# Extra Vector-engine copies into a new SBUF buffer inside the main loop over batch halves

A Trainium2 kernel in raw Bass, reviewed for correctness before it was run.

## The reference

~~~python
import numpy as np
import jax
import jax.numpy as jnp
def _softmax(x, axis=-1):
    return jax.nn.softmax(x, axis=axis)
def _gelu(x):
    return jax.nn.gelu(x, approximate=True)
def _silu(x):
    return jax.nn.silu(x)
def _sigmoid(x):
    return jax.nn.sigmoid(x)
def _layernorm(x, axis=-1, eps=1e-05):
    m = jnp.mean(x, axis=axis, keepdims=True)
    v = jnp.var(x, axis=axis, keepdims=True)
    return (x - m) / jnp.sqrt(v + eps)
def _scatter_add(tgt, idx, src, axis=0):
    return tgt.at[idx].add(src)
def _segment_sum(src, seg, n):
    return jax.ops.segment_sum(src, seg, n)
kernel_name = 'mk_dlrm_tower_d1_rec_r8_0af57e'
def setup_inputs(seed: int=0):
    np.random.seed(seed)
    _w = jnp.asarray
    def _rec_inputs():
        import jax
        import jax.numpy as jnp
        _tk = jax.random.key(seed)
        ids = jnp.stack([jax.random.randint(jax.random.fold_in(_tk, 200 + f), (2048,), 0, v, jnp.int32) for f, v in enumerate([1000, 12500, 1250, 125000, 1000, 12500, 1250, 1250, 1000, 12500, 12500, 12500, 1000, 1250, 1000, 1000, 12500, 12500, 1250, 12500, 1250, 1250, 1250, 1000, 1250, 1250, 1000])], axis=1)
        tbl_0 = 0.05 * jax.random.normal(jax.random.fold_in(_tk, 500 + 0), (1000, 128), jnp.float32)
        tbl_1 = 0.05 * jax.random.normal(jax.random.fold_in(_tk, 500 + 1), (12500, 128), jnp.float32)
        tbl_2 = 0.05 * jax.random.normal(jax.random.fold_in(_tk, 500 + 2), (1250, 128), jnp.float32)
        tbl_3 = 0.05 * jax.random.normal(jax.random.fold_in(_tk, 500 + 3), (125000, 128), jnp.float32)
        tbl_4 = 0.05 * jax.random.normal(jax.random.fold_in(_tk, 500 + 4), (1000, 128), jnp.float32)
        tbl_5 = 0.05 * jax.random.normal(jax.random.fold_in(_tk, 500 + 5), (12500, 128), jnp.float32)
        tbl_6 = 0.05 * jax.random.normal(jax.random.fold_in(_tk, 500 + 6), (1250, 128), jnp.float32)
        tbl_7 = 0.05 * jax.random.normal(jax.random.fold_in(_tk, 500 + 7), (1250, 128), jnp.float32)
        tbl_8 = 0.05 * jax.random.normal(jax.random.fold_in(_tk, 500 + 8), (1000, 128), jnp.float32)
        tbl_9 = 0.05 * jax.random.normal(jax.random.fold_in(_tk, 500 + 9), (12500, 128), jnp.float32)
        tbl_10 = 0.05 * jax.random.normal(jax.random.fold_in(_tk, 500 + 10), (12500, 128), jnp.float32)
        tbl_11 = 0.05 * jax.random.normal(jax.random.fold_in(_tk, 500 + 11), (12500, 128), jnp.float32)
        tbl_12 = 0.05 * jax.random.normal(jax.random.fold_in(_tk, 500 + 12), (1000, 128), jnp.float32)
        tbl_13 = 0.05 * jax.random.normal(jax.random.fold_in(_tk, 500 + 13), (1250, 128), jnp.float32)
        tbl_14 = 0.05 * jax.random.normal(jax.random.fold_in(_tk, 500 + 14), (1000, 128), jnp.float32)
        tbl_15 = 0.05 * jax.random.normal(jax.random.fold_in(_tk, 500 + 15), (1000, 128), jnp.float32)
        tbl_16 = 0.05 * jax.random.normal(jax.random.fold_in(_tk, 500 + 16), (12500, 128), jnp.float32)
        tbl_17 = 0.05 * jax.random.normal(jax.random.fold_in(_tk, 500 + 17), (12500, 128), jnp.float32)
        tbl_18 = 0.05 * jax.random.normal(jax.random.fold_in(_tk, 500 + 18), (1250, 128), jnp.float32)
        tbl_19 = 0.05 * jax.random.normal(jax.random.fold_in(_tk, 500 + 19), (12500, 128), jnp.float32)
        tbl_20 = 0.05 * jax.random.normal(jax.random.fold_in(_tk, 500 + 20), (1250, 128), jnp.float32)
        tbl_21 = 0.05 * jax.random.normal(jax.random.fold_in(_tk, 500 + 21), (1250, 128), jnp.float32)
        tbl_22 = 0.05 * jax.random.normal(jax.random.fold_in(_tk, 500 + 22), (1250, 128), jnp.float32)
        tbl_23 = 0.05 * jax.random.normal(jax.random.fold_in(_tk, 500 + 23), (1000, 128), jnp.float32)
        tbl_24 = 0.05 * jax.random.normal(jax.random.fold_in(_tk, 500 + 24), (1250, 128), jnp.float32)
        tbl_25 = 0.05 * jax.random.normal(jax.random.fold_in(_tk, 500 + 25), (1250, 128), jnp.float32)
        tbl_26 = 0.05 * jax.random.normal(jax.random.fold_in(_tk, 500 + 26), (1000, 128), jnp.float32)
        _rk = jax.random.fold_in(_tk, 7)
        r_bottom_mlp_out = 4.13588e-05 + 0.999923 * jax.random.normal(jax.random.fold_in(_rk, 101), (2048, 128), jnp.float32)
        W_top1 = 0.0405887 * jax.random.normal(jax.random.fold_in(_tk, 801), (607, 512), jnp.float32)
        W_top2 = 0.0441942 * jax.random.normal(jax.random.fold_in(_tk, 802), (512, 256), jnp.float32)
        W_top3 = 0.0625 * jax.random.normal(jax.random.fold_in(_tk, 803), (256, 1), jnp.float32)
        b_top1 = jnp.zeros((512,), jnp.float32)
        b_top2 = jnp.zeros((256,), jnp.float32)
        return (r_bottom_mlp_out, ids, tbl_0, tbl_1, tbl_2, tbl_3, tbl_4, tbl_5, tbl_6, tbl_7, tbl_8, tbl_9, tbl_10, tbl_11, tbl_12, tbl_13, tbl_14, tbl_15, tbl_16, tbl_17, tbl_18, tbl_19, tbl_20, tbl_21, tbl_22, tbl_23, tbl_24, tbl_25, tbl_26, W_top1, b_top1, W_top2, b_top2, W_top3)
    r_bottom_mlp_out, ids, tbl_0, tbl_1, tbl_2, tbl_3, tbl_4, tbl_5, tbl_6, tbl_7, tbl_8, tbl_9, tbl_10, tbl_11, tbl_12, tbl_13, tbl_14, tbl_15, tbl_16, tbl_17, tbl_18, tbl_19, tbl_20, tbl_21, tbl_22, tbl_23, tbl_24, tbl_25, tbl_26, W_top1, b_top1, W_top2, b_top2, W_top3 = _rec_inputs()
    def _L0_rec_setup():
        import jax, jax.numpy as jnp
        import numpy as np
        NUM_FEATURES = 27
        def _tril_indices(F):
            idx = []
            for i in range(F):
                for j in range(i):
                    idx.append(i * F + j)
            return np.asarray(idx, dtype=np.int32)
        TRIL_IDX = _tril_indices(NUM_FEATURES)
        key = jax.random.key(seed)
        k1, k2 = jax.random.split(key)
        B, F, D = (8192, NUM_FEATURES, 128)
        features = jax.random.normal(k1, (B, F, D), dtype=jnp.float32)
        bottom_mlp_out = jax.random.normal(k2, (B, D), dtype=jnp.float32)
        return {'features': features, 'bottom_mlp_out': bottom_mlp_out}
    _L0_rec_all = _L0_rec_setup()
    _L0_rec_in = {k: v for k, v in _L0_rec_all.items() if k in ()}
    del _L0_rec_all
    return {'r_bottom_mlp_out': r_bottom_mlp_out, 'ids': ids, 'tbl_0': tbl_0, 'tbl_1': tbl_1, 'tbl_2': tbl_2, 'tbl_3': tbl_3, 'tbl_4': tbl_4, 'tbl_5': tbl_5, 'tbl_6': tbl_6, 'tbl_7': tbl_7, 'tbl_8': tbl_8, 'tbl_9': tbl_9, 'tbl_10': tbl_10, 'tbl_11': tbl_11, 'tbl_12': tbl_12, 'tbl_13': tbl_13, 'tbl_14': tbl_14, 'tbl_15': tbl_15, 'tbl_16': tbl_16, 'tbl_17': tbl_17, 'tbl_18': tbl_18, 'tbl_19': tbl_19, 'tbl_20': tbl_20, 'tbl_21': tbl_21, 'tbl_22': tbl_22, 'tbl_23': tbl_23, 'tbl_24': tbl_24, 'tbl_25': tbl_25, 'tbl_26': tbl_26, 'W_top1': W_top1, 'b_top1': b_top1, 'W_top2': W_top2, 'b_top2': b_top2, 'W_top3': W_top3}
def reference(r_bottom_mlp_out, ids, tbl_0, tbl_1, tbl_2, tbl_3, tbl_4, tbl_5, tbl_6, tbl_7, tbl_8, tbl_9, tbl_10, tbl_11, tbl_12, tbl_13, tbl_14, tbl_15, tbl_16, tbl_17, tbl_18, tbl_19, tbl_20, tbl_21, tbl_22, tbl_23, tbl_24, tbl_25, tbl_26, W_top1, b_top1, W_top2, b_top2, W_top3):
    import jax
    import jax.numpy as jnp
    def _L0_rec_ref(features, bottom_mlp_out):
        import jax, jax.numpy as jnp
        import numpy as np
        NUM_FEATURES = 27
        def _tril_indices(F):
            idx = []
            for i in range(F):
                for j in range(i):
                    idx.append(i * F + j)
            return np.asarray(idx, dtype=np.int32)
        TRIL_IDX = _tril_indices(NUM_FEATURES)
        B = features.shape[0]
        F = features.shape[1]
        interactions = jnp.einsum('bfd,bgd->bfg', features, features)
        interactions = interactions.reshape(B, F * F)
        x = interactions[:, TRIL_IDX]
        return jnp.concatenate([bottom_mlp_out, x], axis=1)
    e = jnp.stack([tbl_0[ids[:, 0]], tbl_1[ids[:, 1]], tbl_2[ids[:, 2]], tbl_3[ids[:, 3]], tbl_4[ids[:, 4]], tbl_5[ids[:, 5]], tbl_6[ids[:, 6]], tbl_7[ids[:, 7]], tbl_8[ids[:, 8]], tbl_9[ids[:, 9]], tbl_10[ids[:, 10]], tbl_11[ids[:, 11]], tbl_12[ids[:, 12]], tbl_13[ids[:, 13]], tbl_14[ids[:, 14]], tbl_15[ids[:, 15]], tbl_16[ids[:, 16]], tbl_17[ids[:, 17]], tbl_18[ids[:, 18]], tbl_19[ids[:, 19]], tbl_20[ids[:, 20]], tbl_21[ids[:, 21]], tbl_22[ids[:, 22]], tbl_23[ids[:, 23]], tbl_24[ids[:, 24]], tbl_25[ids[:, 25]], tbl_26[ids[:, 26]]], axis=1)
    z = _L0_rec_ref(e, r_bottom_mlp_out)
    z = z.reshape(z.shape[0], -1)
    h = jnp.concatenate([z, r_bottom_mlp_out], axis=1)
    h = jnp.maximum(h @ W_top1 + b_top1, 0.0)
    h = jnp.maximum(h @ W_top2 + b_top2, 0.0)
    y = h @ W_top3
    return y
_drawn_inputs = setup_inputs
def setup_inputs(seed=0):
    import zlib
    import numpy as np
    out = dict(_drawn_inputs(seed))
    spreads = {'b_top1': (0.0, 0.1), 'b_top2': (0.0, 0.1)}
    factors = {'tbl_0': 4.814,
     'tbl_1': 5.115,
     'tbl_2': 4.435,
     'tbl_3': 4.078,
     'tbl_4': 4.742,
     'tbl_5': 4.479,
     'tbl_6': 4.946,
     'tbl_7': 4.196,
     'tbl_8': 4.596,
     'tbl_9': 4.935,
     'tbl_10': 4.397,
     'tbl_11': 4.657,
     'tbl_12': 4.541,
     'tbl_13': 4.353,
     'tbl_14': 4.649,
     'tbl_15': 4.95,
     'tbl_16': 4.77,
     'tbl_17': 4.954,
     'tbl_18': 4.184,
     'tbl_19': 4.291,
     'tbl_20': 4.373,
     'tbl_21': 4.833,
     'tbl_22': 4.613,
     'tbl_23': 4.921,
     'tbl_24': 4.393,
     'tbl_25': 4.892,
     'tbl_26': 4.622}
    for name, (base, spread) in spreads.items():
        noise = np.random.default_rng([zlib.crc32(name.encode()), seed]).standard_normal(out[name].shape)
        drawn = base * np.exp(spread * noise) if base else spread * noise
        out[name] = jnp.asarray(drawn.astype(out[name].dtype))
    for name, factor in factors.items():
        out[name] = (out[name] * factor).astype(out[name].dtype)
    return out
~~~

## The kernel before

This version passed the check below.

~~~python
import concourse.bass as bass
from concourse import mybir
from contextlib import ExitStack
B = 2048
F = 27
D = 128
VOCAB = [1000, 12500, 1250, 125000, 1000, 12500, 1250, 1250, 1000, 12500, 12500, 12500, 1000, 1250,
         1000, 1000, 12500, 12500, 1250, 12500, 1250, 1250, 1250, 1000, 1250, 1250, 1000]
N1, N2 = 512, 256
PAIRS = F * (F - 1) // 2
ROWS = 125
SMALLEST = [f for f in range(F) if VOCAB[f] == 8 * ROWS]
NEXT = [f for f in range(F) if VOCAB[f] == 10 * ROWS]
HOT_TABLES = SMALLEST[:4] + NEXT[:1] + SMALLEST[4:6] + NEXT[1:2] + SMALLEST[6:]
HOT = len(HOT_TABLES)
GATHERED_TABLES = [f for f in range(F) if f not in HOT_TABLES]
GATHERED = len(GATHERED_TABLES)
ORDER = HOT_TABLES + GATHERED_TABLES
CHUNKS = [VOCAB[f] // ROWS for f in HOT_TABLES]
HALF = 128
HALVES = B // HALF
TILE = 2 * HALF
WINDOW = 4
WIDE = WINDOW * HALF
OWN = [[(0, 1)], [(2, 3), (4,)], [(5, 6), (7,)], [(8, 9)]]
PARTS = 2
MASKS = 5
SLOTS = 2
STAGES = 3
PAD = 32
PACK = 2
GRAM_ROWS = (PACK - 1) * PAD + F - 1
COLUMNS = 64
STRIPS = 128 // COLUMNS
STRIP = 16
SET = STRIPS * STRIP
SETS = HALF // SET
X_CHUNKS = 3
WEIGHT_LOADS = 6 + X_CHUNKS
SPLIT = 112
Y_COLUMNS = 32
Y_STRIPS = 128 // Y_COLUMNS
def spread(count, most):
    n = -(-count // most)
    sizes = [count // n + (i < count % n) for i in range(n)]
    return [(sum(sizes[:i]), size) for i, size in enumerate(sizes)]
GROUPS = spread(GATHERED, 4)
NG = len(GROUPS)
RING = 2 * NG
BLOCKS = [(F - X_CHUNKS - 3 * r, F - 1 - 3 * r) for r in range(-(-(F - 1) // X_CHUNKS))]
BLOCK_ROW = [sum(n for _, n in BLOCKS[:r]) for r in range(len(BLOCKS))]
X_ROWS = [sum(n for i, n in BLOCKS if i + c > 0) for c in range(X_CHUNKS)]
assert max(X_ROWS) <= 128
LAST = HALVES - 1
TILES = HALVES // 2
UNITS = TILES + 1
BANKS = 3
def used(n, b):
    return (n - b + BANKS - 1) // BANKS
LOOKUPS = [(ks, 0, m + 1) for m in range(WINDOW) for ks in OWN[m] if len(ks) == 2]
FRONT = len(LOOKUPS)
AFTER = []
for h in range(LAST):
    AFTER.append([len(LOOKUPS) + i for i in range(len(OWN[h % WINDOW]))])
    LOOKUPS += [(ks, h + 1, min(WINDOW, LAST - h)) for ks in OWN[h % WINDOW]]
ENTRIES = [CHUNKS[ks[0]] * len(ks) // 2 for ks, _, _ in LOOKUPS]
def entries_to(n):
    return sum(ENTRIES[:n])
def owner(entry):
    return max(n for n in range(len(LOOKUPS)) if entries_to(n) <= entry)
def lookup_fills(n):
    return [("lookup", n, k) for k in LOOKUPS[n][0]]
LATE = {ks[0]: m for m in range(WINDOW) for ks in OWN[m] if len(ks) == 1}
SPLITS = [k for k in range(HOT) if k not in LATE] + list(LATE)
EXTRA = [[k for k, m in LATE.items() if h <= m] for h in range(max(LATE.values()) + 1)]
EXTRA_IDS = [(h, k) for h, ks in enumerate(EXTRA) for k in ks]
def groups_of(h):
    return range(NG + (h < len(EXTRA)))
FRONT_ORDER = [("lookup", 0), ("lookup", 1), ("transpose", 0, 0), ("transpose", 0, 1), ("lookup", 2),
               ("transpose", 0, 2), ("transpose", 0, 3), ("transpose", 0, 4), ("transpose", 0, 5), ("lookup", 3)]
assert FRONT == 4 and NG == 5
FILLS = []
for what in FRONT_ORDER:
    FILLS += lookup_fills(what[1]) if what[0] == "lookup" else [what]
FRONT_FILLS = len(FILLS)
for h in range(HALVES):
    if h > 0:
        FILLS += [("transpose", h, g) for g in groups_of(h)]
    if h < LAST:
        for n in AFTER[h]:
            FILLS += lookup_fills(n)
NUMBER = {what: n for n, what in enumerate(FILLS)}
def transpose_fill(h, g):
    return NUMBER["transpose", h, g]
def lookup_fill(n, k):
    return NUMBER["lookup", n, k]
def on_scalar(fill):
    return fill < FRONT_FILLS or fill % 2 == 1
def unit_columns(u):
    if u < TILES - 1:
        return u % 2, 0, TILE
    return (TILES - 1) % 2, (u - TILES + 1) * HALF, HALF
def build(nc, tables, idx_d, hot_ids_d, bottom_d, w1_d, wa_d, wb_d, b1_d, w2_d, b2_d, w3_d, ident_d, rowid_d, out_d):
    fp32, i32 = mybir.dt.float32, mybir.dt.int32
    f32r = mybir.dt.float32r
    ALU = mybir.AluOpType
    ACT = mybir.ActivationFunctionType
    ctx = ExitStack()
    with ctx:
        def sb(name, shape, dt):
            return ctx.enter_context(nc.sbuf_tensor(name, shape, dt))
        def ps(name, shape):
            return ctx.enter_context(nc.psum_tensor(name, shape, fp32))
        def sem(name):
            return ctx.enter_context(nc.semaphore(name))
        idx = sb("idx", [128, HALVES * GATHERED + len(EXTRA_IDS)], i32)
        rows = sb("rows", [128, 2, GATHERED * D], fp32)
        eT = sb("eT", [128, HALF, PAD], fp32)
        eH = sb("eH", [128, HOT, WIDE], fp32)
        pairs = sb("pairs", [128, (F - 1) * HALF], fp32)
        x = sb("x", [128, 2, 2, X_CHUNKS * HALF], fp32)
        bottom = sb("bottom", [128, 2, TILE], fp32)
        parts = [sb(f"parts{k}", [128, PARTS, CHUNKS[k] * D], f32r) for k in range(HOT)]
        mask = sb("mask", [128, MASKS, 2 * WIDE], f32r)
        hot_i = sb("hot_i", [128, SLOTS, 2 * WIDE], i32)
        rowid = sb("rowid", [128, 8 + 10], fp32)
        ident = sb("ident", [128, 128], fp32)
        w1 = sb("w1", [128, X_CHUNKS + 1, N1], fp32)
        w2 = sb("w2", [128, N1 // 128, N2], fp32)
        w3 = sb("w3", [128, N2 // 128, Y_COLUMNS], fp32)
        b1 = sb("b1", [128, N1 // 128], fp32)
        b2 = sb("b2", [128, N2 // 128], fp32)
        h1 = sb("h1", [128, N1 // 128, TILE], fp32)
        wb = h1[:, 0:N1 // TILE, :].rearrange("p m s -> p (m s)")
        h2 = sb("h2", [128, N2 // 128, TILE], fp32)
        y = sb("y", [128, TILE // Y_STRIPS], fp32)
        col_bank = [ps(f"col_bank{b}", [128, 512]) for b in range(BANKS)]
        gram_bank = [ps(f"gram_bank{b}", [128, STRIP // PACK, 32 * PACK]) for b in range(BANKS)]
        mlp_bank = [ps(f"mlp_bank{b}", [128, 2, TILE]) for b in range(2)]
        extra_gathered = [sem(f"extra_gathered{h}") for h in range(len(EXTRA))]
        idx_loaded = sem("idx_loaded")
        gathered = [sem(f"gathered{s}") for s in range(RING)]
        rowid_loaded = sem("rowid_loaded")
        ident_loaded = sem("ident_loaded")
        weights_loaded = sem("weights_loaded")
        w1_summed = sem("w1_summed")
        pads_cleared = sem("pads_cleared")
        table_loaded = [sem(f"table_loaded{s}") for s in range(STAGES)]
        high_made = sem("high_made")
        low_made = sem("low_made")
        hot_ids_loaded = [sem(f"hot_ids_loaded{s}") for s in range(SLOTS)]
        masks_made = sem("masks_made")
        masks_used = sem("masks_used")
        col_full = [sem(f"col_full{b}") for b in range(BANKS)]
        col_copied = [sem(f"col_copied{b}") for b in range(BANKS)]
        hot_copied = sem("hot_copied")
        gram_full = [sem(f"gram_full{b}") for b in range(BANKS)]
        gram_copied = [sem(f"gram_copied{b}") for b in range(BANKS)]
        x_loaded = [sem(f"x_loaded{p}") for p in range(2)]
        last_x_loaded = sem("last_x_loaded")
        bottom_loaded = [sem(f"bottom_loaded{p}") for p in range(2)]
        l1_full = sem("l1_full")
        h1_made = sem("h1_made")
        l2_full = sem("l2_full")
        h2_made = sem("h2_made")
        l3_full = sem("l3_full")
        y_made = sem("y_made")
        y_stored = sem("y_stored")
        def rows_of(h, g):
            first, size = GROUPS[g]
            return rows[:, h % 2, first * D:(first + size) * D]
        def stage_of(k):
            at = SPLITS.index(k) % STAGES * 8 * D
            return pairs[:, at:at + CHUNKS[k] * D]
        def extra_row(h, k):
            at = (h % 2 * len(LATE) + list(LATE).index(k)) * D
            return h1[:, 2:4, :].rearrange("p m s -> p (m s)")[:, at:at + D]
        def row_of(k, c):
            at = c if CHUNKS[k] == 8 else 8 + c
            return rowid[0:ROWS, at:at + 1]
        def gathered_count(h, g):
            n = h * NG + g
            return 16 * sum(GROUPS[k % NG][1] for k in range(n % RING, n + 1, RING))
        def transposed(h, g):
            n = transpose_fill(h, g)
            if g == NG:
                ks = EXTRA[h]
                step = ks[1] - ks[0] if len(ks) == 2 else 1
                return eT[:, :, ks[0]:ks[-1] + 1:step], \
                    col_bank[n % BANKS][:, 0:len(ks) * HALF].rearrange("p (f s) -> p s f", s=HALF)
            return eT[:, :, HOT + GROUPS[g][0]:HOT + GROUPS[g][0] + GROUPS[g][1]], \
                col_bank[n % BANKS][:, 0:GROUPS[g][1] * HALF].rearrange("p (f s) -> p s f", s=HALF)
        def looked_up(n, k):
            _, _, wide = LOOKUPS[n]
            first = (WINDOW - wide) * HALF if n < FRONT else 0
            return eH[:, k, first:first + wide * HALF], col_bank[lookup_fill(n, k) % BANKS][:, 0:wide * HALF]
        def pairs_of(s, t, j):
            a = s * SET + t * STRIP
            return pairs[0:F - 1, :].rearrange("p (g s) -> p g s", s=HALF)[:, :, a + j:a + STRIP:PACK]
        def gram_of(b, t, j):
            row = COLUMNS * t + PAD * j
            return gram_bank[b][row:row + F - 1, :, j * (F - 1):(j + 1) * (F - 1)].rearrange("p q g -> p g q")
        def x_block(h, r):
            (i, n), row = BLOCKS[r], BLOCK_ROW[r]
            c = max(0, 1 - i)
            return x[row:row + n, h // 2 % 2, h % 2, c * HALF:X_CHUNKS * HALF], \
                pairs[0:n, (i + c - 1) * HALF:(i + X_CHUNKS - 1) * HALF]
        def layer1_out(u, m):
            if u == TILES:
                return (*col_bank, gram_bank[1].rearrange("p q g -> p (q g)"))[m][:, 0:HALF]
            _, at, size = unit_columns(u)
            return mlp_bank[m // 2][:, m % 2, at:at + size]
        def layer2_out(u, m):
            if u == TILES:
                return gram_bank[2].rearrange("p q g -> p (q g)")[:, m * HALF:(m + 1) * HALF]
            _, at, size = unit_columns(u)
            return mlp_bank[0][:, m, at:at + size]
        def layer3_out(u):
            _, _, size = unit_columns(u)
            if u == TILES:
                return gram_bank[0].rearrange("p q g -> p (q g)")[:, 0:size // Y_STRIPS]
            return mlp_bank[1][:, 0, 0:size // Y_STRIPS]
        block = ctx.enter_context(nc.Block())
        @block.gpsimd
        def _(pool):
            pool.wait_ge(idx_loaded, 16)
            for h in range(HALVES):
                for g, (first, size) in enumerate(GROUPS):
                    before = h * NG + g - RING
                    if before >= 0:
                        n = transpose_fill(before // NG, before % NG)
                        pool.wait_ge(col_full[n % BANKS], n // BANKS + 1)
                    if h >= 2 and g == 0:
                        last = (h - 1) * SETS - 1
                        pool.wait_ge(gram_full[last % BANKS], last // BANKS + 1)
                    for i in range(size):
                        f = first + i
                        pool.indirect_dma_start(
                            out=rows_of(h, g)[:, i * D:(i + 1) * D], out_offset=None, in_=tables[GATHERED_TABLES[f]],
                            in_offset=bass.IndirectOffsetOnAxis(ap=idx[:, h * GATHERED + f:h * GATHERED + f + 1], axis=0),
                        ).then_inc(gathered[(h * NG + g) % RING], 16)
                if h < len(EXTRA):
                    if h >= 2:
                        n = transpose_fill(h - 2, NG)
                        pool.wait_ge(col_full[n % BANKS], n // BANKS + 1)
                    for k in EXTRA[h]:
                        at = HALVES * GATHERED + EXTRA_IDS.index((h, k))
                        pool.indirect_dma_start(
                            out=extra_row(h, k), out_offset=None, in_=tables[HOT_TABLES[k]],
                            in_offset=bass.IndirectOffsetOnAxis(ap=idx[:, at:at + 1], axis=0),
                        ).then_inc(extra_gathered[h], 16)
            for b in range(BANKS):
                pool.wait_ge(gram_copied[b], STRIPS * used(HALVES * SETS, b))
            for r in range(2, len(BLOCKS), 3):
                out, src = x_block(LAST, r)
                pool.dma_start(out, src).then_inc(last_x_loaded, 16)
        @block.sync
        def _(sp):
            def load_table(k):
                src = tables[HOT_TABLES[k]].rearrange("(p c) d -> p (c d)", c=CHUNKS[k])
                for a, b in ((0, SPLIT), (SPLIT, ROWS)):
                    sp.dma_start(stage_of(k)[a:b, :], src[a:b, :]).then_inc(table_loaded[SPLITS.index(k) % STAGES], 16)
            def load_hot_ids(n):
                ks, _, wide = LOOKUPS[n]
                size = len(ks) * wide * HALF
                if n >= SLOTS:
                    sp.wait_ge(masks_made, entries_to(n - SLOTS + 1))
                src = hot_ids_d[n:n + 1, 0:size]
                sp.dma_start(hot_i[:, n % SLOTS, 0:size], src.broadcast_to([128, size])).then_inc(hot_ids_loaded[n % SLOTS], 16)
            def load_bottom(t):
                if t >= 2:
                    sp.wait_ge(l1_full, 2 * (t - 1))
                sp.dma_start(bottom[:, t % 2, :], bottom_d[:, t * TILE:(t + 1) * TILE]).then_inc(bottom_loaded[t % 2], 16)
            def load_x(h, blocks):
                for b in range(BANKS):
                    sp.wait_ge(gram_copied[b], STRIPS * used((h + 1) * SETS, b))
                for r in blocks:
                    out, src = x_block(h, r)
                    sp.dma_start(out, src).then_inc(x_loaded[h % 2], 16)
            def store_y(t):
                sp.wait_ge(y_made, UNITS if t == TILES - 1 else t + 1)
                parts_of_y = 2 if t == TILES - 1 else 1
                out = out_d[:, t * TILE:(t + 1) * TILE].rearrange("a (h c s) -> c (a h) s", h=parts_of_y, c=Y_STRIPS)
                src = y[0:128:Y_COLUMNS, :].rearrange("c (h s) -> c h s", h=parts_of_y)
                sp.dma_start(out, src).then_inc(y_stored, 16)
            sp.dma_start(idx[:, :], idx_d).then_inc(idx_loaded, 16)
            load_table(SPLITS[0])
            load_hot_ids(0)
            sp.dma_start(rowid[:, :], rowid_d).then_inc(rowid_loaded, 16)
            load_table(SPLITS[1])
            load_table(SPLITS[2])
            load_hot_ids(1)
            sp.dma_start(ident[:, :], ident_d).then_inc(ident_loaded, 16)
            for i in range(STAGES, HOT):
                sp.wait_ge(low_made, i - 1 if i == HOT - 1 else i - STAGES + 1)
                load_table(SPLITS[i])
                if i in (4, 6):
                    load_hot_ids(i // 2)
            load_hot_ids(FRONT)
            sp.dma_start(w1[:, X_CHUNKS, :], wa_d).then_inc(weights_loaded, 16)
            sp.dma_start(wb, wb_d).then_inc(weights_loaded, 16)
            for c in range(X_CHUNKS):
                sp.dma_start(w1[0:X_ROWS[c], c, :], w1_d[0:X_ROWS[c], c * N1:(c + 1) * N1]).then_inc(weights_loaded, 16)
            sp.dma_start(w2[:, :, :], w2_d.rearrange("(c p) n -> p c n", p=128)).then_inc(weights_loaded, 16)
            sp.dma_start(w3[:, :, :].rearrange("p c m -> p (c m)"), w3_d).then_inc(weights_loaded, 16)
            sp.dma_start(b1[:, :], b1_d).then_inc(weights_loaded, 16)
            sp.dma_start(b2[:, :], b2_d).then_inc(weights_loaded, 16)
            for n in range(FRONT + 1, AFTER[1][0] + 1):
                load_hot_ids(n)
            for h in range(HALVES):
                if h % 2 == 0:
                    load_bottom(h // 2)
                    if h >= 4:
                        store_y(h // 2 - 2)
                load_x(h, range(0, len(BLOCKS), 3) if h == LAST else range(len(BLOCKS)))
                if h + 1 < LAST:
                    for n in AFTER[h + 1][1:] + (AFTER[h + 2][:1] if h + 2 < LAST else []):
                        load_hot_ids(n)
            store_y(TILES - 2)
            store_y(TILES - 1)
            sp.wait_ge(y_stored, 16 * TILES)
        @block.scalar
        def _(act):
            def make_high(k):
                i = SPLITS.index(k)
                act.wait_ge(table_loaded[i % STAGES], 32 * (i // STAGES) + 32)
                nc.scalar.activation(parts[k][0:ROWS, 0, :], stage_of(k)[0:ROWS, :], ACT.Copy).then_inc(high_made, 1)
            def copy_lookup(n):
                for k in LOOKUPS[n][0]:
                    fill = lookup_fill(n, k)
                    if on_scalar(fill):
                        act.wait_ge(col_full[fill % BANKS], fill // BANKS + 1)
                        out, src = looked_up(n, k)
                        nc.scalar.activation(out, src, ACT.Copy).then_inc(col_copied[fill % BANKS], 1)
            def copy_transposed(h, g):
                fill = transpose_fill(h, g)
                if on_scalar(fill):
                    act.wait_ge(col_full[fill % BANKS], fill // BANKS + 1)
                    out, src = transposed(h, g)
                    nc.scalar.activation(out, src, ACT.Copy).then_inc(col_copied[fill % BANKS], 1)
            def place_hot(h, m):
                ks = [k for k in sum(OWN[m], ()) if h >= len(EXTRA) or k not in EXTRA[h]]
                at, first, last = (h - m - 1) % WINDOW * HALF, ks[0], ks[-1] + 1
                return nc.scalar.activation(eT[:, :, first:last].rearrange("p s f -> p f s"),
                                            eH[:, first:last, at:at + HALF], ACT.Copy)
            def place_early(h):
                for b in range(BANKS):
                    act.wait_ge(gram_full[b], used(h * SETS, b))
                for m in range(WINDOW):
                    if m != (h - 1) % WINDOW:
                        place_hot(h, m)
            def place_late(h):
                for n in AFTER[h - 1]:
                    for k in LOOKUPS[n][0]:
                        fill = lookup_fill(n, k)
                        act.wait_ge(col_copied[fill % BANKS], fill // BANKS + 1)
                place_hot(h, (h - 1) % WINDOW).then_inc(hot_copied, 1)
            def copy_pairs(h):
                if h > 0:
                    act.wait_ge(x_loaded[(h - 1) % 2], 16 * len(BLOCKS) * ((h - 1) // 2 + 1))
                else:
                    act.wait_ge(low_made, HOT)
                for s in range(SETS):
                    n = h * SETS + s
                    act.wait_ge(gram_full[n % BANKS], n // BANKS + 1)
                    for j in range(PACK):
                        last = nc.scalar.activation(pairs_of(s, 1, j), gram_of(n % BANKS, 1, j), ACT.Copy)
                    last.then_inc(gram_copied[n % BANKS], 1)
            def relu1(u, b):
                _, at, size = unit_columns(u)
                act.wait_ge(l1_full, 2 * u + b + 1)
                if u == 0 and b == 0:
                    act.wait_ge(w1_summed, 1)
                for m in range(2 * b, 2 * b + 2):
                    last = nc.scalar.activation(h1[:, m, at:at + size], layer1_out(u, m), ACT.Relu, bias=b1[:, m:m + 1])
                last.then_inc(h1_made, 1)
            def relu2(u):
                _, at, size = unit_columns(u)
                act.wait_ge(l2_full, u + 1)
                for m in range(2):
                    last = nc.scalar.activation(h2[:, m, at:at + size], layer2_out(u, m), ACT.Relu, bias=b2[:, m:m + 1])
                last.then_inc(h2_made, 1)
            def copy_y(u):
                _, at, size = unit_columns(u)
                act.wait_ge(l3_full, u + 1)
                if u > 0:
                    act.wait_ge(y_stored, 16 * min(u, TILES - 1))
                nc.scalar.activation(y[:, at // Y_STRIPS:(at + size) // Y_STRIPS], layer3_out(u), ACT.Copy).then_inc(y_made, 1)
            for k in SPLITS[0:3]:
                make_high(k)
            copy_lookup(0)
            for k in SPLITS[3:6]:
                make_high(k)
            copy_lookup(1)
            copy_transposed(0, 0)
            copy_transposed(0, 1)
            for k in SPLITS[6:8]:
                make_high(k)
            copy_lookup(2)
            for g in (2, 3, 4, 5):
                copy_transposed(0, g)
            for k in LATE:
                make_high(k)
            for m in range(WINDOW):
                for n in [n for n in range(FRONT) if LOOKUPS[n][0] in OWN[m]]:
                    if n == FRONT - 1:
                        copy_lookup(n)
                    for k in LOOKUPS[n][0]:
                        fill = lookup_fill(n, k)
                        act.wait_ge(col_copied[fill % BANKS], fill // BANKS + 1)
                last = place_hot(0, m)
            last.then_inc(hot_copied, 1)
            act.wait_ge(weights_loaded, 16 * WEIGHT_LOADS)
            copy_pairs(0)
            place_early(1)
            for n in AFTER[0]:
                copy_lookup(n)
            place_late(1)
            for h in range(1, HALVES):
                for g in groups_of(h):
                    copy_transposed(h, g)
                if h % 2 == 0 and h >= 4:
                    copy_y(h // 2 - 2)
                copy_pairs(h)
                if h % 2 == 0:
                    relu1(h // 2 - 1, 0)
                elif h >= 3:
                    relu2(h // 2 - 1)
                if h < LAST:
                    place_early(h + 1)
                    for n in AFTER[h]:
                        copy_lookup(n)
                    place_late(h + 1)
                if h % 2 == 0:
                    relu1(h // 2 - 1, 1)
            for b in range(BANKS):
                act.wait_ge(gram_copied[b], STRIPS * used(HALVES * SETS, b))
            for r in range(1, len(BLOCKS), 3):
                out, src = x_block(LAST, r)
                nc.scalar.dma_start(out, src).then_inc(x_loaded[LAST % 2], 16)
            copy_y(TILES - 2)
            relu1(TILES - 1, 0)
            relu1(TILES - 1, 1)
            relu2(TILES - 1)
            for m in range(N1 // 128):
                act.wait_ge(l1_full, 2 * TILES + m + 1)
                nc.scalar.activation(h1[:, m, HALF:TILE], layer1_out(TILES, m), ACT.Relu, bias=b1[:, m:m + 1])\
                    .then_inc(h1_made, 1)
            relu2(TILES)
            for u in range(TILES - 1, UNITS):
                copy_y(u)
        @block.vector
        def _(dve):
            nc.vector.memset(eT[:, :, F:PAD], 0.0).then_inc(pads_cleared, 1)
            def make_masks(n, part=slice(None)):
                ks, _, wide = LOOKUPS[n]
                size = wide * HALF
                dve.wait_ge(hot_ids_loaded[n % SLOTS], 16 * (n // SLOTS) + 16)
                for c in range(ENTRIES[n])[part]:
                    entry = entries_to(n) + c
                    if entry >= MASKS:
                        old = owner(entry - MASKS)
                        at = entry - MASKS - entries_to(old)
                        if at < ENTRIES[old] - 1:
                            dve.wait_ge(masks_used, entries_to(old) - old + at + 1)
                        else:
                            fill = lookup_fill(old, LOOKUPS[old][0][-1])
                            dve.wait_ge(col_full[fill % BANKS], fill // BANKS + 1)
                    ids = hot_i[0:ROWS, n % SLOTS, 0:len(ks) * size]
                    if len(ks) == 2:
                        last = nc.vector.tensor_scalar(mask[0:ROWS, entry % MASKS, 0:2 * size], ids, row_of(ks[0], c), None,
                                                       ALU.is_equal)
                    else:
                        for i in range(2):
                            last = nc.vector.tensor_scalar(mask[0:ROWS, entry % MASKS, i * size:(i + 1) * size], ids,
                                                           row_of(ks[0], 2 * c + i), None, ALU.is_equal)
                    last.then_inc(masks_made, 1)
                    dve.drain()
            def copy_lookup(n):
                for k in LOOKUPS[n][0]:
                    fill = lookup_fill(n, k)
                    if not on_scalar(fill):
                        dve.wait_ge(col_full[fill % BANKS], fill // BANKS + 1)
                        dve.wait_ge(hot_copied, LOOKUPS[n][1])
                        out, src = looked_up(n, k)
                        nc.vector.tensor_copy(out, src).then_inc(col_copied[fill % BANKS], 1)
            def copy_transposed(h, g):
                fill = transpose_fill(h, g)
                if not on_scalar(fill):
                    dve.wait_ge(col_full[fill % BANKS], fill // BANKS + 1)
                    out, src = transposed(h, g)
                    nc.vector.tensor_copy(out, src).then_inc(col_copied[fill % BANKS], 1)
            def copy_pairs(h):
                if h > 0:
                    dve.wait_ge(x_loaded[(h - 1) % 2], 16 * len(BLOCKS) * ((h - 1) // 2 + 1))
                for s in range(SETS):
                    n = h * SETS + s
                    dve.wait_ge(gram_full[n % BANKS], n // BANKS + 1)
                    for j in range(PACK):
                        last = nc.vector.tensor_copy(pairs_of(s, 0, j), gram_of(n % BANKS, 0, j))
                    last.then_inc(gram_copied[n % BANKS], 1)
            dve.wait_ge(rowid_loaded, 16)
            def make_low(k):
                dve.wait_ge(high_made, SPLITS.index(k) + 1)
                nc.vector.tensor_tensor(parts[k][0:ROWS, 1, :], stage_of(k)[0:ROWS, :],
                                        parts[k][0:ROWS, 0, :].bitcast(fp32), ALU.subtract).then_inc(low_made, 1)
            for n in range(FRONT):
                for k in LOOKUPS[n][0]:
                    make_low(k)
                make_masks(n)
            def make_entries(first, end):
                for n in range(FRONT, len(LOOKUPS)):
                    a, b = max(first, entries_to(n)), min(end, entries_to(n + 1))
                    if a < b:
                        make_masks(n, slice(a - entries_to(n), b - entries_to(n)))
            def masks_behind_gram(h):
                n = AFTER[h][0]
                pair_used = entries_to(n + 1) + MASKS
                make_entries(entries_to(n) + MASKS, pair_used)
                copy_lookup(n)
                for single in AFTER[h][1:]:
                    make_entries(pair_used, entries_to(single + 1) + MASKS)
                    copy_lookup(single)
            for k in LATE:
                make_low(k)
            ahead = entries_to(FRONT) + MASKS
            make_entries(entries_to(FRONT), ahead - 2)
            copy_pairs(0)
            make_entries(ahead - 2, ahead)
            masks_behind_gram(0)
            dve.wait_ge(weights_loaded, 16 * WEIGHT_LOADS)
            nc.vector.tensor_tensor(w1[:, X_CHUNKS, :], w1[:, X_CHUNKS, :], wb, ALU.add).then_inc(w1_summed, 1)
            for h in range(1, HALVES):
                for g in groups_of(h):
                    copy_transposed(h, g)
                copy_pairs(h)
                if h < LAST:
                    masks_behind_gram(h)
        @block.tensor
        def _(pe):
            def fill_free(fill):
                if fill >= BANKS:
                    pe.wait_ge(col_copied[fill % BANKS], fill // BANKS)
            def look_up(n):
                ks, _, wide = LOOKUPS[n]
                size, chunks = wide * HALF, CHUNKS[ks[0]]
                for k in ks:
                    fill_free(lookup_fill(n, k))
                    if n < FRONT or k in LATE and n == AFTER[LATE[k]][1]:
                        pe.wait_ge(low_made, SPLITS.index(k) + 1)
                for c in range(chunks):
                    entry = entries_to(n) + c * len(ks) // 2
                    if len(ks) == 2 or c % 2 == 0:
                        pe.wait_ge(masks_made, entry + 1)
                    for i, k in enumerate(ks):
                        fill = lookup_fill(n, k)
                        at = (i if len(ks) == 2 else c % 2) * size
                        for part in range(PARTS):
                            last = nc.tensor.matmul(
                                col_bank[fill % BANKS][:, 0:size], parts[k][0:ROWS, part, c * D:(c + 1) * D],
                                mask[0:ROWS, entry % MASKS, at:at + size], start=(c == 0 and part == 0),
                                stop=(c == chunks - 1 and part == PARTS - 1))
                        if c == chunks - 1:
                            last.then_inc(col_full[fill % BANKS], 1)
                    if c < chunks - 1 and (len(ks) == 2 or c % 2 == 1):
                        last.then_inc(masks_used, 1)
            def transpose(h, g):
                fill = transpose_fill(h, g)
                if g == NG:
                    pe.wait_ge(extra_gathered[h], 16 * len(EXTRA[h]))
                    sources = [extra_row(h, k) for k in EXTRA[h]]
                else:
                    pe.wait_ge(gathered[(h * NG + g) % RING], gathered_count(h, g))
                    sources = [rows_of(h, g)[:, i * D:(i + 1) * D] for i in range(GROUPS[g][1])]
                fill_free(fill)
                for i, src in enumerate(sources):
                    last = nc.tensor.transpose(col_bank[fill % BANKS][:, i * HALF:(i + 1) * HALF], src, ident[:, :])
                last.then_inc(col_full[fill % BANKS], 1)
            def multiply_pairs(h):
                for g in groups_of(h)[-3:]:
                    fill = transpose_fill(h, g)
                    pe.wait_ge(col_copied[fill % BANKS], fill // BANKS + 1)
                pe.wait_ge(hot_copied, h + 1)
                for s in range(SETS):
                    n = h * SETS + s
                    if n >= BANKS:
                        pe.wait_ge(gram_copied[n % BANKS], STRIPS * (n // BANKS))
                    for q in range(STRIP // PACK):
                        for t in range(STRIPS):
                            a = s * SET + t * STRIP + q * PACK
                            last = nc.tensor.matmul(
                                gram_bank[n % BANKS][COLUMNS * t:COLUMNS * t + GRAM_ROWS, q, 0:PACK * (F - 1)],
                                eT[:, a:a + PACK, :].rearrange("p s f -> p (s f)")[:, 0:GRAM_ROWS],
                                eT[:, a:a + PACK, 1:F], start=True, stop=True)
                    last.then_inc(gram_full[n % BANKS], 1)
            def layer1(u, blocks):
                buf, at, size = unit_columns(u)
                for m in blocks:
                    if m == 0:
                        for half in ((0, 1) if u < TILES - 1 else (0,)):
                            pe.wait_ge(x_loaded[half], 16 * len(BLOCKS) * (u + 1))
                        pe.wait_ge(bottom_loaded[buf], 16 * (u // 2 + 1))
                        if u > 0:
                            pe.wait_ge(h2_made, u)
                    if m == 2 and u > 0:
                        pe.wait_ge(y_made, u)
                    nc.tensor.matmul(layer1_out(u, m), w1[:, X_CHUNKS, m * 128:(m + 1) * 128], bottom[:, buf, at:at + size],
                                     start=True, stop=False)
                    for c in range(X_CHUNKS):
                        k = X_ROWS[c]
                        last = nc.tensor.matmul(layer1_out(u, m).rearrange("p (h s) -> p h s", s=HALF),
                                                w1[0:k, c, m * 128:(m + 1) * 128],
                                                x[0:k, buf, at // HALF:(at + size) // HALF, c * HALF:(c + 1) * HALF],
                                                start=False, stop=(c == X_CHUNKS - 1))
                    if m % 2 == 1:
                        last.then_inc(l1_full, 1)
            def last_layer1_bottom():
                pe.wait_ge(gram_copied[1], STRIPS * used(HALVES * SETS, 1))
                for m in range(N1 // 128):
                    nc.tensor.matmul(layer1_out(TILES, m), w1[:, X_CHUNKS, m * 128:(m + 1) * 128],
                                     bottom[:, (TILES - 1) % 2, HALF:TILE], start=True, stop=False)
            def last_layer1_pairs():
                direct = sum(1 for r in range(len(BLOCKS)) if r % 3 != 2)
                pe.wait_ge(x_loaded[LAST % 2], 16 * (len(BLOCKS) * (TILES - 1) + direct))
                pe.wait_ge(last_x_loaded, 16 * (len(BLOCKS) - direct))
                for m in range(N1 // 128):
                    for c in range(X_CHUNKS):
                        k = X_ROWS[c]
                        last = nc.tensor.matmul(layer1_out(TILES, m), w1[0:k, c, m * 128:(m + 1) * 128],
                                                x[0:k, (TILES - 1) % 2, 1, c * HALF:(c + 1) * HALF],
                                                start=False, stop=(c == X_CHUNKS - 1))
                    last.then_inc(l1_full, 1)
            def layer2(u):
                _, at, size = unit_columns(u)
                pe.wait_ge(h1_made, 2 * u + (2 if u < TILES else 4))
                for m in range(N2 // 128):
                    for c in range(N1 // 128):
                        last = nc.tensor.matmul(layer2_out(u, m), w2[:, c, m * 128:(m + 1) * 128],
                                                h1[:, c, at:at + size], start=(c == 0), stop=(c == N1 // 128 - 1))
                last.then_inc(l2_full, 1)
            def layer3(u):
                _, at, size = unit_columns(u)
                pe.wait_ge(h2_made, u + 1)
                part = size // Y_STRIPS
                for c in range(N2 // 128):
                    for t in range(Y_STRIPS):
                        last = nc.tensor.matmul(layer3_out(u)[t * Y_COLUMNS:(t + 1) * Y_COLUMNS, :], w3[:, c, :],
                                                h2[:, c, at + t * part:at + (t + 1) * part],
                                                start=(c == 0), stop=(c == N2 // 128 - 1))
                last.then_inc(l3_full, 1)
            for what, *which in FRONT_ORDER:
                if what == "lookup":
                    look_up(*which)
                else:
                    if which[1] == 0:
                        pe.wait_ge(ident_loaded, 16)
                    transpose(*which)
            pe.wait_ge(pads_cleared, 1)
            multiply_pairs(0)
            for n in AFTER[0]:
                look_up(n)
            for h in range(1, LAST):
                for g in groups_of(h):
                    transpose(h, g)
                if h % 2 == 0:
                    if h >= 4:
                        layer3(h // 2 - 2)
                    if h == 2:
                        pe.wait_ge(weights_loaded, 16 * WEIGHT_LOADS)
                        pe.wait_ge(w1_summed, 1)
                    layer1(h // 2 - 1, range(2))
                elif h >= 3:
                    layer2(h // 2 - 1)
                multiply_pairs(h)
                for n in AFTER[h]:
                    look_up(n)
                if h % 2 == 0:
                    layer1(h // 2 - 1, range(2, 4))
            for g in range(NG):
                transpose(LAST, g)
            layer2(TILES - 2)
            multiply_pairs(LAST)
            layer3(TILES - 2)
            layer1(TILES - 1, range(4))
            last_layer1_bottom()
            layer2(TILES - 1)
            last_layer1_pairs()
            layer2(TILES)
            layer3(TILES - 1)
            layer3(TILES)
def kernel(**inputs):
    import numpy as np
    import concourse.bacc as bacc
    from concourse.bass_utils import run_bass_kernel_spmd
    nc = bacc.Bacc("TRN2", target_bir_lowering=False, num_devices=1)
    arrays = {}
    def put(name, a):
        a = np.ascontiguousarray(a)
        arrays[name] = a
        return nc.dram_tensor(name, a.shape, mybir.dt.from_np(a.dtype), kind="ExternalInput").ap()
    ids = np.asarray(inputs["ids"])
    w_top1 = np.asarray(inputs["W_top1"])
    w1_pairs = np.zeros((max(X_ROWS), X_CHUNKS, N1), w_top1.dtype)
    for (first, n), row in zip(BLOCKS, BLOCK_ROW):
        for i in range(max(first, 1), first + X_CHUNKS):
            for j in range(i):
                a, b = max(ORDER[i], ORDER[j]), min(ORDER[i], ORDER[j])
                w1_pairs[row + j, i - first] = w_top1[D + a * (a - 1) // 2 + b]
    hot_ids = np.zeros((len(LOOKUPS), 2 * WIDE), ids.dtype)
    for n, (ks, first, wide) in enumerate(LOOKUPS):
        part = ids[first * HALF:(first + wide) * HALF, [HOT_TABLES[k] for k in ks]]
        hot_ids[n, 0:part.size] = part.T.reshape(-1)
    w_top3 = np.asarray(inputs["W_top3"])
    w3_padded = np.zeros((128, N2 // 128, Y_COLUMNS), w_top3.dtype)
    w3_padded[:, :, 0] = w_top3.reshape(N2 // 128, 128).T
    gather_ids = ids[:, GATHERED_TABLES].reshape(HALVES, HALF, GATHERED).transpose(1, 0, 2)
    extra_ids = [ids[h * HALF:(h + 1) * HALF, [HOT_TABLES[k]]] for h, k in EXTRA_IDS]
    row_ids = [np.arange(128 * c, dtype=np.float32).reshape(128, c) for c in (8, 10)]
    tables = [put(f"in_tbl_{f}", inputs[f"tbl_{f}"]) for f in range(F)]
    args = [
        put("in_gather_ids", np.concatenate([gather_ids.reshape(HALF, -1)] + extra_ids, axis=1)),
        put("in_hot_ids", hot_ids),
        put("in_bottom", np.asarray(inputs["r_bottom_mlp_out"]).T),
        put("in_w1_pairs", w1_pairs.reshape(-1, X_CHUNKS * N1)),
        put("in_w1_bottom_a", w_top1[0:D]),
        put("in_w1_bottom_b", w_top1[D + PAIRS:]),
        put("in_b1", np.asarray(inputs["b_top1"]).reshape(N1 // 128, 128).T),
        put("in_w2", inputs["W_top2"]),
        put("in_b2", np.asarray(inputs["b_top2"]).reshape(N2 // 128, 128).T),
        put("in_w3", w3_padded.reshape(128, -1)),
        put("in_identity", np.eye(128, dtype=np.float32)),
        put("in_row_of_chunk", np.concatenate(row_ids, axis=1)),
    ]
    out = nc.dram_tensor("out_y", (1, B), mybir.dt.float32, kind="ExternalOutput").ap()
    build(nc, tables, *args, out)
    r = run_bass_kernel_spmd(nc, [arrays], core_ids=[0])
    return r.results[0]["out_y"].reshape(B, 1)
~~~

## The change

The change gives the Vector engine a fixed amount of additional work in every trip of the main loop. It allocates a 400-column fp32 buffer, `spare`. Part of the resident second-layer weights is copied into it six times before the transposed embeddings are evacuated and twelve times before the pair products are. Nothing reads the buffer, so the data path and every semaphore count stay as they were.

~~~diff
--- before.py
+++ after.py
@@ -133,8 +133,9 @@
         h1 = sb("h1", [128, N1 // 128, TILE], fp32)
         wb = h1[:, 0:N1 // TILE, :].rearrange("p m s -> p (m s)")
         h2 = sb("h2", [128, N2 // 128, TILE], fp32)
         y = sb("y", [128, TILE // Y_STRIPS], fp32)
+        spare = sb("spare", [128, 400], fp32)
         col_bank = [ps(f"col_bank{b}", [128, 512]) for b in range(BANKS)]
         gram_bank = [ps(f"gram_bank{b}", [128, STRIP // PACK, 32 * PACK]) for b in range(BANKS)]
         mlp_bank = [ps(f"mlp_bank{b}", [128, 2, TILE]) for b in range(2)]
         extra_gathered = [sem(f"extra_gathered{h}") for h in range(len(EXTRA))]
@@ -529,11 +530,16 @@
             make_entries(ahead - 2, ahead)
             masks_behind_gram(0)
             dve.wait_ge(weights_loaded, 16 * WEIGHT_LOADS)
             nc.vector.tensor_tensor(w1[:, X_CHUNKS, :], w1[:, X_CHUNKS, :], wb, ALU.add).then_inc(w1_summed, 1)
+            def refresh_spare(times):
+                for _ in range(times):
+                    nc.vector.tensor_copy(spare[:, :], w2[:, 0:2, :].rearrange("p c n -> p (c n)")[:, 0:400])
             for h in range(1, HALVES):
+                refresh_spare(6)
                 for g in groups_of(h):
                     copy_transposed(h, g)
+                refresh_spare(12)
                 copy_pairs(h)
                 if h < LAST:
                     masks_behind_gram(h)
         @block.tensor
~~~

## The check

The check is the build for the chip, then a run in the instruction-level simulator with its race detector on. The run must end, and the outputs must be finite and agree with the reference within bounds. The ways it can end:

A. it passes
B. a data race: two accesses to the same memory (SBUF, PSUM or DRAM) that nothing orders, a PSUM bank conflict among them
C. a semaphore race: a wait that different increments can meet, or an increment or clear that is not ordered with a wait and can change what the wait sees
D. deadlock or hang: instructions wait on each other for ever, whether the build finds the cycle, the simulator stops, or the run times out
E. NaN or inf turns up in an output or on the way
F. wrong values: finite, but they differ from the reference by more than the check allows
G. a read of memory that was never written or still holds another tile's data, or an access out of bounds
H. the build refuses the kernel: no space, an operand or instruction that the hardware rules do not allow, or a check of the builder such as low-precision accumulation
I. the chip stops the program with an error

## The review, before the run

**SBUF space.** This is the first place where a new allocation can fail. Bytes per partition before the change:
- `idx` 1108, `rows` 17408, `eT` 16384, `eH` 20480, `pairs` 13312, `x` 6144, `bottom` 2048.
- `parts` is 84 chunks × 2 × 512 = 86016.
- `mask` 20480, `hot_i` 8192, `rowid` 72, `ident` 512.
- `w1` 8192, `w2` 4096, `w3` 256, `b1` and `b2` 24, `h1` 4096, `h2` 2048, `y` 256.

The sum is 211124. The Trainium skill's SBUF page gives about 208 KiB usable on trn2, about 212,800, so about 1,700 bytes were free. `spare` takes 1600, for a total of 212724 with about 100 left. Rounding the four odd-sized tensors to 32 bytes costs 76 more, and to 64 bytes costs 204; the first fits. Rounding to 128 bytes, or a sizeable builder reservation, would not. All 512 columns of the source view would have overflowed, while 400 fit.

**`spare`, write after write.** All 15 × 18 = 270 copies write the same bytes, with no semaphore or drain between the copies of one burst. All are on the Vector engine. Its queue is strict FIFO, and the old and new values are identical. The hazard the Trainium skill's VectorE page measures on one engine is a read after a write, and no instruction reads `spare`. The kernel already relies on in-order completion here: in `make_masks` for a single table, two `tensor_scalar` writes are published by one `last.then_inc(masks_made, 1)`. The doubt left is whether the detector demands explicit order for same-engine rewrites. The old code contains no bare case on this engine that would settle it.

**`w2`, read.** Its only writer is the load counted in `weights_loaded`. The Vector engine has already passed `dve.wait_ge(weights_loaded, 16 * WEIGHT_LOADS)`, which is 144 for exactly nine loads, so all have landed. The tensor engine also only reads `w2`, and no later write exists.

**Shapes and dtypes.** `w2[:, 0:2, :]` is 2 × 256 contiguous columns, flattened to 512 and cut to 400. Source and destination are both [128, 400] fp32, starting at partition 0. The access is in bounds and fully written.

**Semaphores.** The new copies neither wait nor increment, so every count is unchanged and no new wait cycle can form.

**Late Vector engine.** Each place that might have depended on its speed is held by a wait:
- `col_bank`: `fill_free` waits for `col_copied[fill % BANKS]` ≥ `fill // BANKS`. Fill n is therefore blocked until fill n−3 is copied, whichever engine does it.
- `eT`: `multiply_pairs` waits for the last three fills of the half, which cover all three banks, and for `hot_copied` ≥ h + 1.
- `gram_bank`: refilling waits for `STRIPS * (n // BANKS)`, one increment from each copying engine. Neither engine can run ahead and stand in for the other, because the next fill needs both.
- `pairs` to `x`: `load_x` waits for both engines on every bank. The next overwrite waits for `x_loaded[(h - 1) % 2]` at 16 × 9 per use.
- `eH`: Vector copies wait for `hot_copied`. `place_late` waits for `col_copied` before reading.
- `mask` and `hot_i`: reuse follows `masks_used` or `col_full`, and `masks_made`. Delay only makes the consumers wait.

**Shared port.** An fp32 SBUF-to-SBUF copy can run in a two-port mode. The Trainium skill's SBUF page says this blocks GpSimd descriptor generation for the length of the instruction. That delays gathers but cannot lose them, because each `transpose` waits for `gathered` or `extra_gathered`. At about 258 cycles per copy, 18 copies add roughly 5 µs per trip and 73 µs overall, so no timeout is expected.

**Numerics.** No value on the path to `out_d` changes.

The place that deserves least trust is the unsynchronised rewriting of `spare`, followed by the thin SBUF margin.

A 0.75, B 0.11, C 0.01, D 0.02, E 0.005, F 0.01, G 0.01, H 0.08, I 0.005

Forecast: A

## The result

The version failed with a data race.

~~~text
RaceCondition: Single-core race (core 0)
WRITE(spare) without proper synchronization with prior op WRITE(spare) which is DVE instruction #67, but this WRITE is only synchronized with DVE instructions through #64.
Prior Instruction I-2108 : DVE TensorCopy out=[dt.float32@spare_set:[[400, 128], [1, 400]]] in=[dt.float32@w2_set:[[1024, 128], [1, 400]]] 
Current Instruction I-2109 : DVE TensorCopy out=[dt.float32@spare_set:[[400, 128], [1, 400]]] in=[dt.float32@w2_set:[[1024, 128], [1, 400]]] 
~~~

## The repair

A later version passed the same check. Against the failing version:

~~~diff
--- before.py
+++ after.py
@@ -534,11 +534,12 @@
             def refresh_spare(times):
                 for _ in range(times):
                     nc.vector.tensor_copy(spare[:, :], w2[:, 0:2, :].rearrange("p c n -> p (c n)")[:, 0:400])
+                    dve.drain()
             for h in range(1, HALVES):
-                refresh_spare(6)
+                refresh_spare(5)
                 for g in groups_of(h):
                     copy_transposed(h, g)
-                refresh_spare(12)
+                refresh_spare(10)
                 copy_pairs(h)
                 if h < LAST:
                     masks_behind_gram(h)
~~~

## Why

**The fault.** `refresh_spare` runs this line several times in a row with nothing between the runs:

`nc.vector.tensor_copy(spare[:, :], w2[:, 0:2, :].rearrange("p c n -> p (c n)")[:, 0:400])`

Every copy writes the same 400 columns of `spare`. None increments a semaphore, and the Vector engine neither waits nor drains before the next one. For these Vector-engine writes the simulator did not count queue order as ordering. It wants proof that the earlier instruction has finished before the later one touches the same bytes.

**The numbers in the message.** They can be reached by counting the Vector engine's compute instructions in code order, leaving out waits and drains:

- the `memset` of the pads: #1
- eight `make_low` and 32 masks for the four front lookups: through #41
- two `make_low` for `LATE`: through #43
- `make_entries(entries_to(FRONT), ahead - 2)`, three masks: through #46
- `copy_pairs(0)`, four sets of two copies: through #54
- `make_entries(ahead - 2, ahead)`, two masks: through #56
- `masks_behind_gram(0)`, eight masks: through #64
- its `copy_lookup`: fills 14 and 15, of which only the even one is the Vector engine's: #65
- the `tensor_tensor` into `w1`: #66
- the first copy of `refresh_spare(6)` at h = 1: #67

Number 64 is the last mask, and `make_masks` ends each entry with `dve.drain()`. That is the last point at which the engine is known to be empty. The waits after it concern `col_full`, `hot_copied` and `weights_loaded`, and none of them proves that #65 or later has finished.

The second copy, I-2109, therefore starts with knowledge "only synchronized with DVE instructions through #64" while its predecessor on `spare` is #67. The message shows the same output pattern for both instructions.

**The repair.** The line `dve.drain()` after the copy removes the fault. The Trainium skill's PSUM page says a drain waits until the engine is fully idle, so each copy has finished before the next begins. The drain after the last copy of a burst also separates that burst from the next, in the same trip or a later one. This is a real ordering, not a silenced check, although the data did not need it.

The change from 6 to 5 and from 12 to 10 copies has nothing to do with the race. Any burst of two or more undrained copies contains the same adjacent pair. The versions with other counts but no drain, and with the old counts plus the drain, were not run.

A semaphore increment on each copy, with a Vector-engine wait before the next, should also order them (not run).

**What the evidence leaves open.** The check stopped at this pair, so later pairs in the failing version were never judged. The numbering rule above is inferred from a count that fits both numbers; the message does not state it.

## On a chip

The values show no harm: every copy writes identical bytes taken from `w2`, and no instruction reads `spare`, so any order of the writes leaves the same contents and the output does not depend on them. This rests on the code. The Trainium skill's VectorE page measures stale same-engine reads after writes, and nothing shown measures a write after a write on the Vector engine.

## The review in hindsight

The review put its finger on the right object, calling "the unsynchronised rewriting of `spare`" the place of least trust, but gave B only 0.11 and forecast A. The step that went wrong is "Its queue is strict FIFO, and the old and new values are identical." Queue order was taken for proof that the earlier write had finished before the later one, and equal values were taken to matter to a detector that compares accesses.

The precedent it cited does not carry over. `last.then_inc(masks_made, 1)` publishes two writes to disjoint columns to another engine, and a drain follows it; it says nothing about two writes to the same bytes.

The review then wrote that "The old code contains no bare case on this engine that would settle it". That absence was itself evidence. Vector-engine rewrites of `mask` and `pairs` go through waits. In the front part the Scalar engine even waits on `col_copied` increments from its own copies before `place_hot` reads `eH`.

The closing of SBUF space, semaphore counts and the effect of a slower Vector engine was sound. The repaired version, with `spare` unchanged in size, built and passed.

## What to carry to other kernels

When instructions are added by hand to a kernel without automatic synchronisation, check every pair on one engine that touches the same bytes, scratch buffers that nobody reads included. Queue order and identical values did not satisfy the race detector; a drain between the writes did. On an engine other than the tensor engine, look between the earlier and the later instruction for a drain, or for a wait that proves the earlier one finished; if there is none, treat the pair as unordered. If the passing code never rewrites bytes on that engine without a wait in between, treat that as a sign that the order is needed.
